# A change to a kernel

A Trainium2 kernel in raw Bass. Each change is traced through the code before it is run; then its result is given, and at the end why.

## The inputs

The reference program's inputs, by name, type and shape:

~~~text
x: float32 [16, 256, 256]
ctx_768: float32 [16, 120, 192]
mask_BxS_bf1: bool [16, 256]
mask_BxS2_bf1: bool [16, 120]
L0_xattn_Wq: float32 [256, 512]
L0_xattn_Wk: float32 [192, 512]
L0_xattn_Wv: float32 [192, 512]
L0_xattn_Wo: float32 [512, 256]
L0_xattn_bo: float32 [256]
L0_ffn_weight: float32 [256, 256]
L0_ffn_bias: float32 [256]
L1_xattn_w_q: float32 [256, 256]
L1_xattn_b_q: float32 [256]
L1_xattn_w_k: float32 [192, 256]
L1_xattn_b_k: float32 [256]
L1_xattn_w_v: float32 [192, 256]
L1_xattn_b_v: float32 [256]
L1_xattn_w_o: float32 [256, 256]
L1_xattn_b_o: float32 [256]
L1_ffn_gate_w: float32 [16, 256]
L1_ffn_expert_w: float32 [16, 256, 256]
L1_ffn_expert_b: float32 [16, 256]
L2_xattn_Wq: float32 [256, 1024]
L2_xattn_Wk: float32 [192, 1024]
L2_xattn_Wv: float32 [192, 1024]
L2_xattn_Wout: float32 [1024, 256]
L2_xattn_bout: float32 [256]
L2_ffn_ternary_weight: int32 [256, 256]
L2_ffn_bias: float32 [256]
L2_ffn_act_scale: float32 []
L3_xattn_Wq: float32 [256, 128]
L3_xattn_Wk: float32 [192, 128]
L3_xattn_Wv: float32 [192, 256]
L3_xattn_W_film_in: float32 [256, 512]
L3_xattn_b_film_in: float32 [512]
L3_xattn_W_film_out: float32 [256, 512]
L3_xattn_b_film_out: float32 [512]
L3_xattn_g_norm_in: float32 [256]
L3_xattn_b_norm_in: float32 [256]
L3_xattn_g_norm_out: float32 [256]
L3_xattn_b_norm_out: float32 [256]
L3_xattn_g_ffn: float32 [256]
L3_xattn_b_ffn: float32 [256]
L3_xattn_W1: float32 [256, 1024]
L3_xattn_b1: float32 [1024]
L3_xattn_W2: float32 [1024, 256]
L3_xattn_b2: float32 [256]
L3_xattn_log_dt: float32 [256]
L3_xattn_A_re: float32 [256, 64]
L3_xattn_A_im: float32 [256, 64]
L3_xattn_C_re: float32 [256, 64]
L3_xattn_C_im: float32 [256, 64]
L3_xattn_D_skip: float32 [256]
L3_xattn_mod_gate: float32 []
L3_ffn_Wr: float32 [8, 256]
L3_ffn_Wqkv: float32 [8, 256, 384]
L3_ffn_Wo: float32 [8, 128, 256]
~~~

## The kernel

This version passes the check below. Parts that the changes do not touch are left out, as marked.

~~~python
from contextlib import ExitStack
import numpy as np
import concourse.bass as bass
from concourse import mybir
F32 = mybir.dt.float32
BF16 = mybir.dt.bfloat16
F32R = mybir.dt.float32r
I32 = mybir.dt.int32
U32 = mybir.dt.uint32
U8 = mybir.dt.uint8
ALU = mybir.AluOpType
ACT = mybir.ActivationFunctionType
AX = mybir.AxisListType
P = 128
B, S, D = 16, 256, 256
NCTX, DC = 120, 192
# ... lines 17 to 19 left out
CP = DC // 2
# ... lines 21 to 31 left out
        self.sem, self.base = sem, 0
    def count(self, n):
        return self.base + n + 1
class Chain:
    def __init__(self, eng, sem):
        self.eng, self.sem, self.n = eng, sem, 0
# ... lines 38 to 41 left out
    def restart_always(self):
        self.eng.sem_clear(self.sem)
        self.n = 0
# ... lines 45 to 82 left out
        self.psum = ctx.enter_context(nc.psum_tensor("psum", [P, 8, 512], F32))
# ... lines 84 to 140 left out
def place_states(nc, w, ctx):
    w.held["states"] = ctx.enter_context(nc.sbuf_tensor("ssm_states", [P, len(STATE_PARTS), HALF_D], F32))
def place_powers(nc, w, ctx):
    w.held["powers"] = ctx.enter_context(nc.sbuf_tensor("powers", [P, DK, TILES * P], F32))
    w.held["spare"] = ctx.enter_context(nc.sbuf_tensor("spare", [P, SPARE], F32))
def state(w, name, upto=None):
    first = STATE_AT[name]
    if upto is None:
# ... lines 149 to 281 left out
def attention_and_int8_stage(nc, w, ctx):
# ... lines 283 to 297 left out
    ctx_t = sb("ctx_t", [CP, 2, B, NCTX])
    ctx_b = sb("ctx_b", [CP, 2, NCTX])
# ... lines 300 to 329 left out
    sig = w.counter
# ... lines 331 to 333 left out
    ctx_copied, k_psum, k_ready, v_psum, v_ready = (
        sig(n) for n in ("ctx_copied", "k_psum", "k_ready", "v_psum", "v_ready"))
    xn_ready, xn_t_psum, xn_t_ready = sig("xn_ready"), sig("xn_t_psum"), sig("xn_t_ready")
    q_psum, q_ready = sig("q_psum"), sig("q_ready")
    scores_psum, shifted, exped = sig("scores_psum"), sig("shifted"), sig("exped")
# ... lines 339 to 365 left out
    with nc.allow_non_contiguous_dma(reason="rows of a weight for each part"), nc.Block() as block:
        @block.sync
        def _(sp):
# ... lines 369 to 372 left out
            ctx_rows = io["ctx_t"].rearrange("(k p) b j -> p k b j", p=CP)
            for k in range(2):
                sp.dma_start(ctx_t[:, k, 0:FIRST_CTX, :], ctx_rows[:, k, 0:FIRST_CTX, :]).then_inc(keys_loaded.sem, 16)
# ... lines 376 to 383 left out
            for k in range(2):
                sp.dma_start(ctx_t[:, k, FIRST_CTX:B, :], ctx_rows[:, k, FIRST_CTX:B, :]).then_inc(ctx_loaded.sem, 16)
# ... lines 386 to 392 left out
        def _(pool):
            chain = Chain(pool, w.chains["pool"])
            def turn(t, s, batch, exists):
                if s == 0:
                    chain.restart_always()
                if s == 0 and exists(4):
                    if exists(2):
                        pool.wait_ge(v_psum.sem, v_psum.count(batch + 1))
                    pool.tensor_copy(ctx_b[:, :, :], ctx_t[:, :, batch + 2, :]).then_inc(ctx_copied.sem, 1)
# ... lines 402 to 426 left out
            chain.restart_always()
        @block.vector
        def _(dve):
# ... lines 430 to 450 left out
            def turn(t, s, batch, exists):
                if s == 0:
                    chain.restart_always()
# ... lines 454 to 512 left out
            chain.restart_always()
# ... lines 514 to 565 left out
        def _(pe):
# ... lines 567 to 576 left out
            def turn(t, s, batch, exists):
# ... lines 578 to 604 left out
                if s == 0 and exists(4):
                    pe.wait_ge(ctx_copied.sem, ctx_copied.count(batch + 2))
                    for m in range(parts):
                        for k in range(2):
                            last = pe.matmul(w.psum[:, k_bank, m * NCTX:(m + 1) * NCTX],
                                             wk[:, k, m * P:(m + 1) * P], ctx_b[:, k, :],
                                             start=(k == 0), stop=(k == 1))
                    last.then_inc(k_psum.sem, 1)
                if s == 1 and exists(3):
                    for k in range(2):
                        last = pe.matmul(w.psum[0:NCTX, v_bank, 0:inner], ctx_b[:, k, :], wv[:, k, :],
# ... lines 616 to 664 left out
    w.advance(**{name: B for name in ("ctx_copied", "k_psum", "k_ready", "v_psum", "v_ready")})
# ... lines 666 to 672 left out
def narrow_heads_stage(tag, q_w, k_w, v_w, o_w, o_b, q_b, k_b, v_b):
# ... lines 674 to 681 left out
    def place(nc, w, ctx):
# ... lines 683 to 690 left out
        ctx_t = sb("ctx_t", [CP, 2, B, NCTX])
        bq = sb("bq", [P, parts])
        bk = sb("bk", [P, parts])
        w.held[tag] = (wq, wk, wv, wo, bo, bv, ctx_t, bq, bk, 16 * 9)
    def issue(sp, w):
        io = w.io
        wq, wk, wv, wo, bo, bv, ctx_t, bq, bk, _ = w.held[tag]
# ... lines 698 to 706 left out
        sp.dma_start(ctx_t[:, :, :, :],
                     io["ctx_t"].rearrange("(k p) b j -> p k b j", p=CP)).then_inc(loaded.sem, 16)
    def stage(nc, w, ctx):
        def sb(name, shape, dt=F32):
            return ctx.enter_context(nc.sbuf_tensor(f"{tag}_{name}", shape, dt))
        wq, wk, wv, wo, bo, bv, ctx_t, bq, bk, all_loaded = w.held[tag]
# ... lines 713 to 718 left out
        ctx_b = sb("ctx_b", [CP, 2, NCTX])
# ... lines 720 to 732 left out
        sig = w.counter
        ctx_copied, k_psum, k_ready, v_psum, v_ready = (
            sig(n) for n in ("ctx_copied", "k_psum", "k_ready", "v_psum", "v_ready"))
        xn_ready, xn_t_psum, xn_t_ready = sig("xn_ready"), sig("xn_t_psum"), sig("xn_t_ready")
        q_psum, q_ready = sig("q_psum"), sig("q_ready")
        scores_psum, shifted, exped = sig("scores_psum"), sig("shifted"), sig("exped")
# ... lines 739 to 763 left out
        with nc.Block() as block:
# ... lines 765 to 768 left out
            def _(pool):
# ... lines 770 to 772 left out
                def turn(t, s, batch, exists):
                    if s == 0:
                        chain.restart_always()
                    if s == 1 and exists(3):
                        if exists(1):
                            pool.wait_ge(v_psum.sem, v_psum.count(batch + 1))
                        pool.tensor_copy(ctx_b[:, :, :], ctx_t[:, :, batch + 2, :]).then_inc(ctx_copied.sem, 1)
# ... lines 780 to 800 left out
                chain.restart_always()
            @block.vector
            def _(dve):
# ... lines 804 to 822 left out
                def turn(t, s, batch, exists):
                    if s == 0:
                        chain.restart_always()
# ... lines 826 to 850 left out
                chain.restart_always()
# ... lines 852 to 907 left out
            def _(pe):
# ... lines 909 to 916 left out
                def turn(t, s, batch, exists):
# ... lines 918 to 942 left out
                    if s == 1 and exists(3):
                        pe.wait_ge(ctx_copied.sem, ctx_copied.count(batch + 2))
                        if exists(1):
                            pe.wait_ge(prob_t_ready.sem, prob_t_ready.count((t + 1) * groups + 1))
                        for m in range(parts):
                            for k in range(2):
                                last = pe.matmul(kv_cols[:, m * NCTX:(m + 1) * NCTX], wk[:, k, m * P:(m + 1) * P],
                                                 ctx_b[:, k, :], start=(k == 0), stop=(k == 1))
                        last.then_inc(k_psum.sem, 1)
                    if s == 0 and exists(2):
                        if exists(1):
                            pe.wait_ge(prob_t_ready.sem, prob_t_ready.count((t + 1) * groups + 1))
                        for k in range(2):
                            last = pe.matmul(kv_cols[0:NCTX, :], ctx_b[:, k, :], wv[:, k, :], start=(k == 0),
# ... lines 957 to 1010 left out
        w.advance(**{name: B for name in ("ctx_copied", "k_psum", "k_ready", "v_psum", "v_ready")})
# ... lines 1012 to 1021 left out
def place_experts(nc, w, ctx):
    w.held["experts"] = ctx.enter_context(nc.sbuf_tensor("moe_we", [P, DK, EXPERTS, D], F32))
# ... lines 1024 to 1070 left out
def experts_stage(nc, w, ctx):
# ... lines 1072 to 1090 left out
    sig = w.counter
# ... lines 1092 to 1098 left out
    with nc.Block() as block:
        @block.gpsimd
        def _(pool):
# ... lines 1102 to 1108 left out
            with pool.Fori(0, B) as i:
                chain.restart_always()
                for s in range(LANES):
                    prepare(i * LANES + s + 1, 1 - s)
            chain.restart_always()
        @block.vector
        def _(dve):
# ... lines 1116 to 1167 left out
            chain.restart_always()
            with dve.Fori(0, B - 1) as i:
                chain.restart_always()
                for s in range(LANES):
                    tile(i * LANES + s, s, True)
            chain.restart_always()
            for s in range(LANES):
                tile(TILES - LANES + s, s, s == 0)
            chain.restart_always()
# ... lines 1177 to 1248 left out
def global_attention_stage(nc, w, ctx):
# ... lines 1250 to 1265 left out
    ctx_room = sb("ctx_t", [P, 2, KEYS])
    ctx_t = ctx_room[0:CP, :, :]
# ... lines 1268 to 1285 left out
    sig = w.counter
# ... lines 1287 to 1292 left out
    scores_psum, bias_ready, exped = sig("scores_psum"), sig("shifted"), sig("exped")
# ... lines 1294 to 1311 left out
    with nc.Block() as block:
        @block.sync
        def _(sp):
            sp.dma_start(ctx_t[:, :, :], io["ctx_t"].rearrange("(k p) b j -> p k (b j)", p=CP)
# ... lines 1316 to 1323 left out
        def _(pool):
            chain = Chain(pool, w.chains["pool"])
            chain.restart_always()
# ... lines 1327 to 1335 left out
            chain.restart_always()
        @block.vector
        def _(dve):
            chain = Chain(dve, w.chains["dve"])
            chain.restart_always()
# ... lines 1341 to 1364 left out
            chain.restart_always()
# ... lines 1366 to 1391 left out
        def _(pe):
            for i in range(B):
# ... lines 1394 to 1401 left out
                if i in KEYS_BEHIND:
# ... lines 1403 to 1406 left out
                    for k in range(2):
                        last = pe.matmul(w.psum[:, c, 0:chunk], wk[:, k, :], ctx_t[:, k, c * chunk:(c + 1) * chunk],
# ... lines 1409 to 1423 left out
    with nc.Block() as block:
# ... lines 1425 to 1441 left out
        def _(pool):
            chain = Chain(pool, w.chains["pool"])
            chain.restart_always()
# ... lines 1445 to 1454 left out
            chain.restart_always()
            far_powers(pool, w, chain, ctx_room)
            chain.restart_always()
        @block.vector
        def _(dve):
# ... lines 1460 to 1495 left out
            def head(h, first, last):
                chain.restart_always()
# ... lines 1498 to 1525 left out
            chain.restart_always()
# ... lines 1527 to 1533 left out
            chain.restart_always()
# ... lines 1535 to 1595 left out
        def _(pe):
# ... lines 1597 to 1602 left out
            def keys(h, c, free):
                if c == 0:
                    pe.wait_ge(kv_loaded.sem, kv_loaded.base + 32 * h + 32)
                if free is not None:
                    pe.wait_ge(exped.sem, exped.count(free + c))
                for k in range(2):
                    last = pe.matmul(w.psum[:, c, 0:chunk], wk[:, k, :], ctx_t[:, k, c * chunk:(c + 1) * chunk],
                                     start=(k == 0), stop=(k == 1))
                last.then_inc(k_psum.sem, 1)
            def values(h, s, bank):
                for e, a in enumerate(shares[s]):
                    for k in range(2):
                        last = pe.matmul(w.psum[:, bank, e * dim:(e + 1) * dim], ctx_t[:, k, a * P:(a + 1) * P],
# ... lines 1616 to 1622 left out
            def scores(n, par, j, new_keys=None, fresh=False):
# ... lines 1624 to 1626 left out
                for c in range(chunks):
                    if new_keys is not None and j == 0:
# ... lines 1629 to 1740 left out
def ternary_and_spectrum_stage(nc, w, ctx):
# ... lines 1742 to 1761 left out
    sig = w.counter
# ... lines 1763 to 1778 left out
    with nc.allow_non_contiguous_dma(reason="biases by partition"), nc.Block() as block:
# ... lines 1780 to 1790 left out
        def _(pool):
            chain = Chain(pool, w.chains["pool"])
            chain.restart_always()
# ... lines 1794 to 1810 left out
        def _(dve):
            chain = Chain(dve, w.chains["dve"])
            chain.restart_always()
# ... lines 1814 to 1951 left out
def place_selective(nc, w, ctx):
# ... lines 1953 to 1956 left out
    w.held["selective"] = {
# ... lines 1958 to 1964 left out
        "vision_u8": keep("vision_u8", [P, B, NCTX], U8), "ctx_t": keep("ctx_t", [CP, 2, B, NCTX])}
def issue_selective(sp, w):
# ... lines 1967 to 1970 left out
    sp.dma_start(held["ctx_t"][:, :, :, :],
                 io["ctx_t"].rearrange("(k p) b j -> p k b j", p=CP)).then_inc(loaded.sem, 16)
# ... lines 1973 to 1986 left out
def selective_stage(nc, w, ctx):
# ... lines 1988 to 1994 left out
    text_u8, vision_u8, ctx_t, g_ffn, b_ffn = (held[n] for n in ("text_u8", "vision_u8", "ctx_t", "g_ffn", "b_ffn"))
# ... lines 1996 to 2005 left out
        return flat.rearrange(f"p ({' '.join(names)}) -> p {' '.join(names)}",
                              **{c: n for c, n in zip(names[1:], shape[2:])})
    rows_high = sb("rows_high", [2, D], F32R)
    row_parts = sb("row_parts", [P, D], F32R)
    is_low = sb("is_low", [2, 1])
    ones_r = sb("ones_r", [P, P], F32R)
    text = sb("text", [P, TILES])
    vision = sb("vision", [P, B, NCTX])
    ctx_b = sb("ctx_b", [CP, 2, NCTX])
    k_t = sb("k_t", [P, NCTX])
    wv_t = sb("wv_t", [P, DK, 2, CP])
    v_film = sb("v_film", [CP, 2, 4 * D])
    ctx_film = [sb(f"ctx_film{n}", [NCTX + 1, 4 * D]) for n in range(2)]
    q_t = sb("q_t", [P, LANES, P])
    top = sb("top", [P, heads, LANES])
    best = sb("best", [P, heads, LANES, 8])
    total = sb("total", [P, heads, LANES])
    mean = sb("mean", [P, LANES, NCTX])
    mean_t = sb("mean_t", [NCTX + 1, LANES, P])
    hid = reused(0, [P, HT, LANES, P])
    film = hid.rearrange("p (n k x) l t -> p n k (x l t)", n=2, k=DK)
    u_in = [reused(0, [P, LANES, D]) for _ in range(2)]
    scale_out = [reused(0, [P, LANES, D]) for _ in range(2)]
    prod = [reused(1, [P, DK, D]) for _ in range(4)]
    spectrum = reused(1, [P, 2 * DK, D])
    shift_out = reused(1, [P, LANES, D])
    xl = [reused(2, [P, LANES, D]) for _ in range(2)]
    xt_base = [reused(2, [P, LANES, D]) for _ in range(2)]
    mods_in = reused(2, [P, LANES, 2 * D])
    score = reused(2, [P, heads, LANES, NCTX])
    rest = reused(2, [P, heads, LANES, NCTX])
    y = reused(2, [P, LANES, D])
    xt = reused(2, [P, LANES, D])
    h = reused(2, [P, LANES, D])
    h_t = reused(2, [P, DK, LANES, P])
    xl_t = reused(2, [P, DK, LANES, P])
    norms = {half: (sb(f"stats_{half}", [P, LANES, 6]), sb(f"mean_var_{half}", [P, LANES, 2]),
                    sb(f"rstd_{half}", [P, LANES]), sb(f"offset_{half}", [P, LANES])) for half in "ab"}
    rstd_of_normed = [sb(f"rstd_of_normed{n}", [P, LANES]) for n in range(2)]
    minus_one = sb("minus_one", [P, LANES])
    sig = w.counter
    loaded, late_loaded = sig("selective_loaded"), sig("late_weights_loaded")
    all_loaded = 16 * 16
    rows_ready, b1_psum, w1_ready = sig("rows_ready"), sig("b1_psum"), sig("w1_ready")
    film_loaded, v_psum, v_ready = sig("rest_loaded"), sig("v_psum"), sig("v_ready")
    all_film_loaded = film_loaded.base + 16 * 8
    once = ("ctx_copied", "kv_ready", "kv_copied", "xl_ready", "xl_t_psum", "xl_t_ready", "q_psum", "q_ready",
            "scores_half", "scores_psum", "scores_kept", "struck", "exped", "mean_ready", "mean_t_psum", "mean_t_ready",
            "stats_a", "rstd_a", "rstd_normed", "u_base", "yn_ready", "film_in_psum", "film_in_ready", "film_out_psum", "film_out_ready", "u_ready", "base_ready",
            "y_psum", "xt_made", "h_ready", "h_t_psum", "h_t_ready", "ffn_psum", "ffn_kept", "x_biased", "x_updated")
    twice = ("ctx_film_psum", "ctx_film_ready", "freq_psum", "spec_ready", "stats_b", "rstd_b")
    four_times = ("hid_psum", "hid_ready")
    def need(eng, name, n):
# ... lines 2059 to 2067 stand in the diff
        for n in range(B - 4, B + 1):
            iteration((n + 3, (n + 3) % 2) if n + 3 < B else None, (n + 2, n % 2) if n + 2 < B else None,
                      (n + 1, (n + 1) % 2) if n + 1 < B else None, (n, n % 2) if n < B else None, n - 1)
    def scale_rows(pool, chain, half, n):
        _, mean_var, r, offset = norms[half]
        need(pool, f"stats_{half}", n)
        pool.tensor_tensor(offset[:, :], mean_var[:, :, 0], minus_one[:, :], ALU.mult)
        chain.link(pool.tensor_tensor(r[:, :], mean_var[:, :, 1], w.eps[:, :], ALU.add))
        chain.link(pool.tensor_tensor(r[:, :], r[:, :], w.neg_half[:, :], ALU.pow))
        pool.tensor_tensor(offset[:, :], offset[:, :], r[:, :], ALU.mult).then_inc(sig(f"rstd_{half}").sem, 1)
    def scale_normed_rows(pool, chain, p):
        _, mean_var, r, _ = norms["a"]
        r2 = rstd_of_normed[p][:, :]
        chain.link(pool.tensor_tensor(r2, mean_var[:, :, 1], r[:, :], ALU.mult))
        chain.link(pool.tensor_tensor(r2, r2, r[:, :], ALU.mult))
        chain.link(pool.tensor_tensor(r2, r2, w.eps[:, :], ALU.add))
        pool.tensor_tensor(r2, r2, w.neg_half[:, :], ALU.pow).then_inc(sig("rstd_normed").sem, 1)
    def both_tiles(i):
        return w.x_res[:, bass.ds(i * LANES, LANES), :]
    with nc.Block() as block:
        @block.sync
        def _(sp):
            io = w.io
            for n, end in enumerate(("in", "out")):
                sp.dma_start(film[:, n, :, :], io[f"L3_xattn_W_film_{end}"].rearrange("(k p) n -> p k n", p=P)
                             ).then_inc(film_loaded.sem, 16)
                for p in range(2):
                    sp.dma_start(ctx_film[p][NCTX:NCTX + 1, FILM_AT[f"film_{end}"]],
                                 io[f"L3_xattn_b_film_{end}"].partition_broadcast(1)).then_inc(film_loaded.sem, 16)
            for s in range(LANES):
                sp.dma_start(mean_t[NCTX:NCTX + 1, s, :], io["upto"][0:1, :]).then_inc(film_loaded.sem, 16)
        @block.gpsimd
# ... lines 2100 to 2109 stand in the diff
                if done is not None:
                    scale_rows(pool, chain, "b", 2 * done + 1)
                if M:
                    i, p = M
                    need(pool, "xl_ready", i - 1)
                    scale_rows(pool, chain, "a", i)
                    need(pool, "u_base", i - 2)
                    scale_normed_rows(pool, chain, p)
                if now:
                    i, p = now
                    scale_rows(pool, chain, "b", 2 * i)
                    need(pool, "xl_ready", i)
                    pool.tensor_tensor(both_tiles(i), both_tiles(i),
                                       rows["b_norm_out"][:, :].unsqueeze(1).to_broadcast([P, LANES, D]),
                                       ALU.add).then_inc(sig("x_biased").sem, 1)
                if F:
                    i, p = F
                    need(pool, "u_base", i)
                    need(pool, "film_in_ready", i)
                    chain.link(pool.tensor_tensor(u_in[p], u_in[p], mods_in[:, :, 0:D], ALU.mult))
                    pool.tensor_tensor(u_in[p], u_in[p], mods_in[:, :, D:2 * D],
                                       ALU.add).then_inc(sig("u_ready").sem, 1)
                    need(pool, "film_out_ready", i)
                    need(pool, "xt_made", i - 2)
                    pool.tensor_tensor(xt_base[p], xl[p], shift_out, ALU.add).then_inc(sig("base_ready").sem, 1)
            over_iterations(pool, iteration)
            chain.restart_always()
        @block.vector
        def _(dve):
            chain = Chain(dve, w.chains["dve"])
            link = chain.link
# ... lines 2141 to 2147 stand in the diff
            def prepare_bias():
                dve.tensor_scalar(is_low[:, :], w.ident[0:2, 1:2], -1.0, None, ALU.mult)
                dve.tensor_copy(ones_r[:, :], w.ones[:, :])
                dve.memset(row_parts[:, :].bitcast(F32), 0.0)
                link(dve.tensor_copy(rows_high[:, :], bias_rows[:, :]))
                dve.scalar_tensor_tensor(row_parts[0:2, :], rows_high[:, :].bitcast(F32), is_low[:, :],
                                         bias_rows[:, :], ALU.mult, ALU.add).then_inc(rows_ready.sem, 1)
                skip = rows["D_skip"][:, :].unsqueeze(1).to_broadcast([P, DK, D])
                dve.tensor_tensor(by_cos[:, :, :], by_cos[:, :, :], skip, ALU.add)
                link(dve.tensor_tensor(by_last[:, :, :], by_last[:, :, :], skip, ALU.add))
            def scale_w1():
                dve.wait_ge(b1_psum.sem, b1_psum.count(0))
                dve.tensor_tensor(b1[:, :], b1[:, :], w.psum[:, 7, 0:HT], ALU.add)
                for k in range(DK):
                    ins = dve.tensor_scalar(w1[:, k, :], w1[:, k, :], g_ffn[:, k:k + 1], None, ALU.mult)
                ins.then_inc(w1_ready.sem, 1)
            def stats(half, n, x):
                st, mean_var, _, _ = norms[half]
                for s in range(LANES):
                    ins = dve.bn_stats(st[:, s, :], x(s))
                link(ins)
                for s in range(LANES):
                    ins = dve.bn_aggr(mean_var[:, s, :], st[:, s, :])
                link(ins)
                dve.engine_nop().then_inc(sig(f"stats_{half}").sem, 1)
            def x_tile(i):
                return lambda s: w.x_res[:, i * LANES + s, :]
            def choose(i):
                lanes = [(hd, s) for hd in range(heads) for s in range(LANES)]
                for turn in range(top_k // 8):
                    src = score if turn == 0 else rest
                    for hd, s in lanes:
                        ins = dve.max(best[:, hd, s, :], src[:, hd, s, :])
                    link(ins)
                    for hd, s in lanes:
                        ins = dve.match_replace(rest[:, hd, s, :], best[:, hd, s, :], src[:, hd, s, :], STRUCK)
                    link(ins)
                    if turn == 0:
                        link(dve.tensor_scalar(top[:, :, :], best[:, :, :, 0], -scale, None, ALU.mult))
                        dve.engine_nop().then_inc(sig("struck").sem, 1)
            def average(i):
                need(dve, "exped", i)
                link(dve.scalar_tensor_tensor(score, rest, STRUCK, score, ALU.is_equal, ALU.mult))
                link(dve.tensor_reduce(total[:, :, :], score, AX.X, ALU.add))
                link(dve.reciprocal(total[:, :, :], total[:, :, :]))
                link(dve.tensor_tensor(total[:, :, :], total[:, :, :],
                                       text[:, bass.ds(i * LANES, LANES)].unsqueeze(1)
                                       .to_broadcast([P, heads, LANES]), ALU.mult))
                need(dve, "mean_t_psum", i - 1)
                for s in range(LANES):
                    ins = dve.tensor_scalar(mean[:, s, :], score[:, 0, s, :], total[:, 0, s:s + 1], None, ALU.mult)
                link(ins)
                for hd in range(1, heads):
                    for s in range(LANES):
                        ins = dve.scalar_tensor_tensor(mean[:, s, :], score[:, hd, s, :], total[:, hd, s:s + 1],
                                                       mean[:, s, :], ALU.mult, ALU.add)
                    link(ins)
                dve.engine_nop().then_inc(sig("mean_ready").sem, 1)
            def iteration(M, T, F, now, done):
                chain.restart_always()
                x_cos = w.psum[:, 4, :].rearrange("p (k d) -> p k d", d=D)
                x_sin = w.psum[:, 5, :].rearrange("p (k d) -> p k d", d=D)
                if done is not None:
                    need(dve, "ffn_psum", done)
                    link(dve.tensor_tensor(xt, w.psum[:, 4:6, 0:D], xt, ALU.add))
                    dve.engine_nop().then_inc(sig("ffn_kept").sem, 1)
                    stats("b", 2 * done + 1, lambda s: xt[:, s, :])
                if M:
# ... lines 2216 to 2221 stand in the diff
                    need(dve, "y_psum", i - 1)
                    dve.tensor_tensor(prod[0], x_cos, by_cos[:, :, :], ALU.mult)
                    dve.tensor_tensor(prod[2], x_cos, by_sin[:, :, :], ALU.mult)
                    need(dve, "freq_psum", 2 * i + 1)
                    link(dve.tensor_tensor(prod[1], x_sin, by_sin[:, :, :], ALU.mult))
                    dve.tensor_tensor(spectrum[:, 0:DK, :], prod[0], prod[1],
                                      ALU.subtract).then_inc(sig("spec_ready").sem, 1)
                    link(dve.tensor_tensor(prod[3], x_sin, by_last[:, :, :], ALU.mult))
                    dve.tensor_tensor(spectrum[:, DK:2 * DK, :], prod[2], prod[3],
                                      ALU.add).then_inc(sig("spec_ready").sem, 1)
                if T:
                    i, p = T
                    need(dve, "freq_psum", 2 * (i - 2) + 1)
                    need(dve, "xl_ready", i)
                    need(dve, "rstd_normed", i)
                    for s in range(LANES):
                        ins = dve.scalar_tensor_tensor(u_in[p][:, s, :], xl[p][:, s, :], rstd_of_normed[p][:, s:s + 1],
                                                       rows["g_norm_in"][:, :], ALU.mult, ALU.mult)
# ... lines 2240 to 2245 stand in the diff
                                           ALU.mult))
                    need(dve, "x_biased", done)
                    dve.tensor_tensor(both_tiles(done), both_tiles(done), y, ALU.add).then_inc(sig("x_updated").sem, 1)
                if now:
                    i, p = now
                    need(dve, "film_out_ready", i)
                    need(dve, "y_psum", i)
                    link(dve.tensor_tensor(xt, w.psum[:, 6:8, 0:D], scale_out[p], ALU.mult))
                    need(dve, "base_ready", i)
                    link(dve.tensor_tensor(xt, xt, xt_base[p], ALU.add))
                    dve.engine_nop().then_inc(sig("xt_made").sem, 1)
                    stats("b", 2 * i, lambda s: xt[:, s, :])
                if T:
                    i, p = T
                    need(dve, "scores_psum", i)
                    places = [P, 2, heads, NCTX]
                    link(dve.tensor_tensor(score.rearrange("p (k h) l j -> p k (h l) j", k=2),
                                           w.psum[:, 0:2, 0:4 * NCTX].rearrange("p k (x j) -> p k x j", j=NCTX),
                                           vision[:, i, :].unsqueeze(1).unsqueeze(1).to_broadcast(places), ALU.add))
# ... lines 2265 to 2275 stand in the diff
        def _(act):
            act.wait_ge(loaded.sem, all_loaded)
            def keep_v_film():
                act.wait_ge(v_psum.sem, v_psum.count(0))
                act.activation(wv_t[:, :, :, :], w.psum[:, 6, 0:DK * 2 * CP]
                               .rearrange("p (c k m) -> p c k m", c=DK, m=CP), ACT.Copy).then_inc(v_ready.sem, 1)
                for n in range(2):
                    for k in range(2):
                        act.wait_ge(v_psum.sem, v_psum.count(1 + 2 * n + k))
                        act.activation(v_film[:, k, n * 2 * D:(n + 1) * 2 * D], w.psum[0:CP, 4 + 2 * n + k, :],
                                       ACT.Copy).then_inc(v_ready.sem, 1)
            def keep_ctx_film(i, p, n):
                need(act, "ctx_film_psum", 2 * i + n)
                act.activation(ctx_film[p][0:NCTX, n * 2 * D:(n + 1) * 2 * D], w.psum[0:NCTX, 4 + n, :],
                               ACT.Copy).then_inc(sig("ctx_film_ready").sem, 1)
            def normalise(half, x, to):
                _, _, r, offset = norms[half]
                for s in range(LANES):
                    ins = act.activation(to[:, s, :], x(s), ACT.Identity, scale=r[:, s:s + 1], bias=offset[:, s:s + 1])
                return ins
            def iteration(M, T, F, now, done):
                if T:
                    i, p = T
                    need(act, "rstd_a", i)
                    need(act, "base_ready", i - 2)
                    normalise("a", lambda s: w.x_res[:, i * LANES + s, :], xl[p]).then_inc(sig("xl_ready").sem, 1)
                    need(act, "kv_ready", i)
                    act.activation(k_t[:, :], w.psum[:, 0, 0:NCTX], ACT.Copy).then_inc(sig("kv_copied").sem, 1)
                if F:
                    i, p = F
                    need(act, "mean_t_psum", i)
                    act.activation(mean_t[0:NCTX, :, :], w.psum[0:NCTX, 1, 0:LANES * P].rearrange(
                        "p (l t) -> p l t", t=P), ACT.Copy).then_inc(sig("mean_t_ready").sem, 1)
                if done is not None:
                    need(act, "rstd_b", 2 * done + 1)
                    normalise("b", lambda s: xt[:, s, :], y).then_inc(sig("yn_ready").sem, 1)
                if T:
                    i, p = T
                    need(act, "xl_t_psum", i)
                    act.activation(xl_t, w.psum[:, 1, :].rearrange("p (k l t) -> p k l t", k=DK, t=P),
                                   ACT.Copy).then_inc(sig("xl_t_ready").sem, 1)
                if T:
                    i, p = T
                    need(act, "q_psum", i)
                    act.activation(q_t[:, :, :], w.psum[:, 1, 0:LANES * P].rearrange("p (l t) -> p l t", t=P),
                                   ACT.Copy).then_inc(sig("q_ready").sem, 1)
                if T and isinstance(T[0], int) and T[0] == 0:
                    keep_v_film()
                if F:
                    i, p = F
                    need(act, "film_in_psum", i)
                    need(act, "u_ready", i - 1)
# ... lines 2328 to 2352 left out
                if now:
                    i, p = now
                    for c in range(4):
                        need(act, "hid_psum", i * 4 + c)
                        for m in range(2):
                            j = 2 * c + m
                            ins = act.activation(hid[:, j, :, :], w.psum[:, 4 + c, m * D:(m + 1) * D]
                                                 .rearrange("p (l t) -> p l t", t=P),
                                                 ACT.Gelu, bias=b1[:, j:j + 1])
                        ins.then_inc(sig("hid_ready").sem, 1)
                if F:
                    i, p = F
                    need(act, "film_out_psum", i)
                    need(act, "xt_made", i - 2)
                    act.activation(scale_out[p], w.psum[:, 2:4, 0:D], ACT.Identity, scale=gate[:, 0:1],
                                   bias=w.ones[:, 0:1])
                    need(act, "base_ready", i - 1)
                    act.activation(shift_out, w.psum[:, 2:4, D:2 * D], ACT.Copy,
                                   scale=gate[:, 0:1]).then_inc(sig("film_out_ready").sem, 1)
            over_iterations(act, iteration)
        @block.tensor
        def _(pe):
            pe.wait_ge(loaded.sem, all_loaded)
            def shift_b1():
                pe.wait_ge(late_loaded.sem, 16 * 4)
                for j in range(HT):
                    for k in range(DK):
                        last = pe.matmul(w.psum[:, 7, j:j + 1], w1[:, k, j * P:(j + 1) * P], b_ffn[:, k:k + 1],
                                         start=(k == 0), stop=(k == DK - 1))
                last.then_inc(b1_psum.sem, 1)
            def films(i, p, name):
                for s in range(LANES):
                    last = pe.matmul(w.psum[:, 2 + s, :], mean_t[:, s, :], ctx_film[p][:, FILM_AT[name]],
                                     start=True, stop=True)
                last.then_inc(sig(f"{name}_psum").sem, 1)
            def values_by_film():
                pe.wait_ge(film_loaded.sem, all_film_loaded)
                for c in range(DK):
                    for k in range(2):
                        at = (c * 2 + k) * CP
                        last = pe.transpose(w.psum[:, 6, at:at + CP], wv[:, k, c * P:(c + 1) * P], w.ident[0:CP, 0:CP])
                last.then_inc(v_psum.sem, 1)
                pe.wait_ge(v_ready.sem, v_ready.count(0))
                for n in range(2):
                    for k in range(2):
                        for c in range(DK):
                            last = pe.matmul(w.psum[0:CP, 4 + 2 * n + k, :], wv_t[:, c, k, :], film[:, n, c, :],
                                             start=(c == 0), stop=(c == DK - 1))
                        last.then_inc(v_psum.sem, 1)
                pe.wait_ge(v_ready.sem, v_ready.count(4))
            def ctx_by_film(i, n):
                for k in range(2):
                    last = pe.matmul(w.psum[0:NCTX, 4 + n, :], ctx_b[:, k, :], v_film[:, k, n * 2 * D:(n + 1) * 2 * D],
# ... lines 2406 to 2413 stand in the diff
                    need(pe, "ctx_copied", i)
                    for k in range(2):
                        last = pe.matmul(w.psum[:, 0, 0:NCTX], wk[:, k, :], ctx_b[:, k, :], start=(k == 0), stop=(k == 1))
                    last.then_inc(sig("kv_ready").sem, 1)
                if F:
                    i, p = F
                    need(pe, "mean_ready", i)
                    for s in range(LANES):
                        last = pe.transpose(w.psum[0:NCTX, 1, s * P:(s + 1) * P], mean[:, s, :], w.ident[:, :])
                    last.then_inc(sig("mean_t_psum").sem, 1)
                if now:
# ... lines 2425 to 2432 stand in the diff
                                             forward[:, s, f * P:(f + 1) * P], u_in[p][:, s, :],
                                             start=(s == 0), stop=(s == LANES - 1))
                        if f % 2 == 1:
                            last.then_inc(sig("freq_psum").sem, 1)
                if F:
                    need(pe, "mean_t_ready", F[0])
                if T:
                    i, p = T
                    need(pe, "kv_copied", i)
                    need(pe, "xl_ready", i)
                    for k in range(DK):
                        for s in range(LANES):
                            at = (k * LANES + s) * P
                            last = pe.transpose(w.psum[:, 1, at:at + P], xl[p][:, s, k * P:(k + 1) * P],
                                                w.ident[:, :])
                    last.then_inc(sig("xl_t_psum").sem, 1)
                if T:
                    i, p = T
                    need(pe, "xl_t_ready", i)
                    for k in range(DK):
                        last = pe.matmul(w.psum[:, 1, 0:LANES * P], wq[:, k, :], xl_t[:, k, :, :],
                                         start=(k == 0), stop=(k == DK - 1))
# ... lines 2455 to 2460 stand in the diff
                        for s in range(LANES):
                            last = pe.matmul(w.psum[:, 6 + s, 0:D], backward[:, f, s, :],
                                             spectrum[:, f, :], start=(f == 0), stop=(f == 3))
                    last.then_inc(sig("y_psum").sem, 1)
                if T:
                    i, p = T
                    need(pe, "q_ready", i)
                    for odd in range(2):
                        if odd:
                            need(pe, "scores_half", i)
                        for s in range(LANES):
                            for hd in (odd, 2 + odd):
                                part = slice(hd * dim, (hd + 1) * dim)
                                at = (odd * LANES + s) * NCTX
                                last = pe.matmul(w.psum[:, hd // 2, at:at + NCTX], q_t[part, s, :], k_t[part, :],
                                                 start=True, stop=True)
# ... lines 2477 to 2482 stand in the diff
                    need(pe, "ctx_film_ready", 2 * i + 1)
                    films(i, p, "film_in")
                if T and isinstance(T[0], int) and T[0] == 0:
                    values_by_film()
                if T:
                    ctx_by_film(T[0], 0)
                if now:
                    i, p = now
                    need(pe, "h_ready", i)
                    for k in range(DK):
                        for s in range(LANES):
                            at = (k * LANES + s) * P
                            last = pe.transpose(w.psum[:, 7, at:at + P], h[:, s, k * P:(k + 1) * P], w.ident[:, :])
                    last.then_inc(sig("h_t_psum").sem, 1)
                if T:
                    ctx_by_film(T[0], 1)
                if now:
                    i, p = now
                    need(pe, "h_t_ready", i)
                    for c in range(4):
                        if T and c < 2:
                            need(pe, "ctx_film_ready", 2 * T[0] + c)
                        for m in range(2):
                            j = 2 * c + m
                            for k in range(DK):
                                last = pe.matmul(w.psum[:, 4 + c, m * D:(m + 1) * D],
                                                 w1[:, k, j * P:(j + 1) * P], h_t[:, k, :, :],
                                                 start=(k == 0), stop=(k == DK - 1))
                        last.then_inc(sig("hid_psum").sem, 1)
                if F:
                    i, p = F
                    need(pe, "film_in_ready", i)
                    films(i, p, "film_out")
                if now:
                    i, p = now
                    need(pe, "hid_ready", i * 4 + 1)
                    if isinstance(i, int) and i == 0:
                        pe.wait_ge(rows_ready.sem, rows_ready.count(0))
                    for s in range(LANES):
                        pe.matmul(w.psum[:, 4 + s, 0:D], ones_r[:, :], row_parts[:, :], start=True, stop=False)
                    for j in range(HT):
                        if j % 2 == 0 and j >= 4:
                            need(pe, "hid_ready", i * 4 + j // 2)
                        for s in range(LANES):
                            last = pe.matmul(w.psum[:, 4 + s, 0:D], hid[:, j, s, :], w2[:, j, :],
                                             start=False, stop=(j == HT - 1))
                    last.then_inc(sig("ffn_psum").sem, 1)
            over_iterations(pe, iteration)
    w.advance(**{name: B for name in once})
    w.advance(**{name: 2 * B for name in twice})
    w.advance(**{name: 4 * B for name in four_times})
    w.advance(rows_ready=1, b1_psum=1, w1_ready=1, v_psum=5, v_ready=5)
    film_loaded.base = all_film_loaded
def chosen_attention_stage(nc, w, ctx):
# ... lines 2537 to 2579 left out
    sig = w.counter
# ... lines 2581 to 2589 left out
    def need(eng, name, n):
        if n >= 0:
            eng.wait_ge(sig(name).sem, sig(name).count(n))
# ... lines 2593 to 2598 left out
    with nc.Block() as block:
# ... lines 2600 to 2619 left out
        def _(pool):
            chain = Chain(pool, w.chains["pool"])
            chain.restart_always()
# ... lines 2623 to 2638 left out
            chain.restart_always()
        @block.vector
        def _(dve):
            chain = Chain(dve, w.chains["dve"])
            chain.restart_always()
# ... lines 2644 to 2745 left out
            chain.restart_always()
# ... lines 2747 to 2824 left out
                last.then_inc(sig("scores_psum").sem, 1)
# ... lines 2826 to 2973 left out
def lay_out(inputs):
# ... lines 2975 to 2982 left out
    arrays["ctx_t"] = np.ascontiguousarray(np.transpose(array("ctx_768"), (2, 0, 1)))
# ... lines 2984 to 3010 left out
~~~

## The check

Each version is built for the chip and then run in the instruction-level simulator with its race detector on. The run must end, and the outputs must be finite and agree with the reference within bounds. A version can fail by a data race, a semaphore race, a deadlock, NaN or inf, wrong values, a read of memory that it has not written, or a refusal by the build. The simulator fills memory that was never written with NaN and refuses most reads of bytes that still belong to an earlier tile. The race detector takes semaphore waits and drains, with what follows from them, as order. Queue order serves between TensorE's matmuls and transposes, except in the row-tile case below; on another engine it does not order a compute instruction's write after an earlier compute instruction's read, whatever the distance. It also counts as data races, when nothing orders them, two engines on one PSUM bank and 32-partition quadrant, reads included; two matmuls from different row tiles of one tiling mode into one bank and quadrant; and two Pool instructions in which different Q7 cores both read or both write the same 16 partitions, the cores being counted from each operand's start partition. A wait on an engine's compute instruction covers its earlier compute instructions. Most reads of SBUF or PSUM bytes last written under another tensor's name are refused, padding included.

## Change 1, to the kernel above

~~~diff
--- before.py
+++ after.py
@@ -2059,9 +2059,13 @@
         if not (isinstance(n, int) and n < 0):
             eng.wait_ge(sig(name).sem, sig(name).count(n))
     def over_iterations(eng, iteration):
-        for n in range(-3, 2):
-            iteration((n + 3, (n + 3) % 2), (n + 2, n % 2) if n >= -2 else None, (n + 1, (n + 1) % 2) if n >= -1 else None,
-                      (n, n % 2) if n >= 0 else None, n - 1 if n >= 1 else None)
+        iteration((0, 0), None, None, None, None)
+        iteration((1, 1), (0, 0), None, None, None)
+        iteration((2, 0), (1, 1), None, None, None)
+        iteration(None, None, (0, 0), None, None)
+        iteration((3, 1), (2, 0), None, (0, 0), None)
+        iteration(None, None, (1, 1), None, None)
+        iteration((4, 0), (3, 1), (2, 0), (1, 1), 0)
         with eng.Fori(1, B // 2 - 2) as t:
             iteration((2 * t + 3, 1), (2 * t + 2, 0), (2 * t + 1, 1), (2 * t, 0), 2 * t - 1)
             iteration((2 * t + 4, 0), (2 * t + 3, 1), (2 * t + 2, 0), (2 * t + 1, 1), 2 * t)
@@ -2100,10 +2104,11 @@
         def _(pool):
             chain = Chain(pool, w.chains["pool"])
             pool.wait_ge(loaded.sem, all_loaded)
+            pool.tensor_copy(ctx_b[:, :, :], ctx_t[:, :, 0, :]).then_inc(sig("ctx_copied").sem, 1)
             chain.link(pool.memset(minus_one[:, :], -1.0))
             def iteration(M, T, F, now, done):
                 chain.restart_always()
-                if T:
+                if T and not (isinstance(T[0], int) and T[0] == 0):
                     i, p = T
                     need(pool, "ctx_film_psum", 2 * i - 1)
                     pool.tensor_copy(ctx_b[:, :, :], ctx_t[:, :, i, :]).then_inc(sig("ctx_copied").sem, 1)
@@ -2141,7 +2146,6 @@
             def prepare_rows():
                 dve.wait_ge(loaded.sem, all_loaded)
                 dve.tensor_copy(text[:, :], text_u8[:, :])
-                chain.restart_always()
                 link(dve.tensor_scalar(vision[:, :, :], vision_u8[:, :, :], -1.0, 3.0e38, ALU.add, ALU.mult))
                 link(dve.tensor_scalar(vision[:, :, :], vision[:, :, :], 3.0e38, None, ALU.mult))
                 link(dve.tensor_scalar(text[:, :], text[:, :], 1.0 / heads, None, ALU.mult))
@@ -2216,6 +2220,8 @@
                     i, p = M
                     need(dve, "rstd_normed", i - 1)
                     stats("a", i, x_tile(i))
+                    if isinstance(i, int) and i == 0:
+                        prepare_rows()
                 if now:
                     i, p = now
                     need(dve, "freq_psum", 2 * i)
@@ -2240,6 +2246,8 @@
                     link(ins)
                     dve.tensor_tensor(u_in[p], u_in[p], rows["b_norm_in"][:, :].unsqueeze(1).to_broadcast([P, LANES, D]),
                                       ALU.add).then_inc(sig("u_base").sem, 1)
+                    if isinstance(i, int) and i == 0:
+                        prepare_bias()
                 if done is not None:
                     need(dve, "yn_ready", done)
                     link(dve.tensor_tensor(y, y, rows["g_norm_out"][:, :].unsqueeze(1).to_broadcast([P, LANES, D]),
@@ -2265,11 +2273,8 @@
                     dve.engine_nop().then_inc(sig("scores_kept").sem, 1)
                     choose(i)
                     average(i)
-                if T and isinstance(T[0], int) and T[0] == 0:
-                    prepare_bias()
                 if T and isinstance(T[0], int) and T[0] == 1:
                     scale_w1()
-            prepare_rows()
             over_iterations(dve, iteration)
             chain.restart_always()
         @block.scalar
@@ -2406,8 +2411,6 @@
                                      start=(k == 0), stop=(k == 1))
                 last.then_inc(sig("ctx_film_psum").sem, 1)
             def iteration(M, T, F, now, done):
-                if T and isinstance(T[0], int) and T[0] == 1:
-                    shift_b1()
                 if T:
                     i, p = T
                     need(pe, "scores_kept", i - 1)
@@ -2425,8 +2428,6 @@
                     i, p = now
                     need(pe, "u_ready", i)
                     need(pe, "ffn_kept", i - 1)
-                    if isinstance(i, int) and i == 0:
-                        pe.wait_ge(w1_ready.sem, w1_ready.count(0))
                     for f in range(4):
                         for s in range(LANES):
                             last = pe.matmul(w.psum[:, 4 + f // 2, (f % 2) * D:(f % 2 + 1) * D],
@@ -2455,6 +2456,8 @@
                     last.then_inc(sig("q_psum").sem, 1)
                 if now:
                     i, p = now
+                    if isinstance(i, int) and i == 0:
+                        pe.wait_ge(w1_ready.sem, w1_ready.count(0))
                     for f in range(4):
                         if f % 2 == 0:
                             need(pe, "spec_ready", 2 * i + f // 2)
@@ -2477,6 +2480,8 @@
                         if not odd:
                             last.then_inc(sig("scores_half").sem, 1)
                     last.then_inc(sig("scores_psum").sem, 1)
+                if T and isinstance(T[0], int) and T[0] == 1:
+                    shift_b1()
                 if F:
                     i, p = F
                     need(pe, "film_out_ready", i - 1)
~~~

### Trace

1. The hunks, in order.
 - `over_iterations`: the five-trip lead-in becomes seven literal calls. F0 and F1 get calls of their own, after T1 and after (M3, T2, now0). This touches Pool, DVE, ACT and PE, every parity buffer and PSUM banks 0 to 7.
 - Pool: the copy of `ctx_t[:, :, 0, :]` into `ctx_b`, with its `ctx_copied` increment, moves ahead of the iterations. The T0 copy is skipped.
 - DVE `prepare_rows`: one chain restart is removed (`text`, `vision`). The call moves behind `stats("a", 0)`.
 - DVE `prepare_bias`: moves from the end of T0 to just after `u_base` 0 (`is_low`, `ones_r`, `row_parts`, `rows_high`, `by_cos`, `by_last`).
 - PE `shift_b1` (bank 7, `late_loaded`, `b1_psum`): moves from the head of the T1 call to just after T1's scores.
 - PE wait on `w1_ready`: moves from before the frequency matmuls (banks 4, 5) to before the y matmuls (banks 6, 7).

2. Pool copy. Does it read `ctx_t` too early? It follows `pool.wait_ge(loaded.sem, all_loaded)`. It gives `ctx_copied` its first increment, the one that PE's `need(pe, "ctx_copied", 0)` expects. T1 still waits for `ctx_film_psum` index 1 and adds the second increment. The neighbouring memset writes `minus_one`, which is other memory, and both operands of the copy start at partition 0. Closed.

3. `prepare_rows`. DVE now runs `stats("a", 0, ...)` before it waits for `loaded`. Those stats read `w.x_res` and write `stats_a` and `mean_var_a`, none of which is a weight loaded here. The chain was restarted at the top of the call, and its counting continues through the added links. The copy to `text` is followed by linked vision operations, and a wait on a later DVE instruction covers the copy before `text` is scaled. `vision` is first read in T0, one call later. Closed.

4. `prepare_bias`. It runs after prepared rows and after the `loaded` wait. `is_low` is written two instructions before the linked `rows_high` copy, and that link covers it before `scalar_tensor_tensor` reads it. `by_cos` and `by_last` are first used in now0, behind the last link. PE waits for `rows_ready` before reading `row_parts`. Closed.

5. `shift_b1` at T1. Who last used bank 7? `values_by_film` in T0 wrote it and ACT read it. PE ended T0's function with `pe.wait_ge(v_ready.sem, v_ready.count(4))`, all five increments. The next reader is DVE's `scale_w1`, after `b1_psum`. PE then writes bank 4 and bank 5 through `ctx_by_film`, banks 1, 2 and 3 in F0, and banks 4 and 5 in now0's frequency matmuls. The first new write to banks 6 and 7 is y, which now stands behind `w1_ready`. The last of the scaling instructions carries that increment and so covers the bank 7 read. `w1` and `b1` are consumed only later. Closed.

6. Does the new order deadlock? In call 3, DVE's `average(1)` needs `mean_t_psum` index 0, which PE issues only in call 4. PE must leave call 3 first. Its waits there are `scores_kept` 0, `ctx_copied` 1, `kv_copied` 1, `xl_ready` 1, `xl_t_ready` 1, `q_ready` 1, `scores_half` 1's gate and `late_loaded`. The printed line increments `scores_half` and then waits `need(pe, "scores_half", i)`, which PE satisfies itself. None depends on `average(1)`. PE reaches F0, whose `mean_ready` 0 came from T0, so DVE is released. In call 5, PE's now0 needs `u_ready` 0, given by Pool's F0 in call 4. ACT's T2 needs `base_ready` 0, given by the same F0. No cycle appears in the printed lines. The ACT lines 2328 to 2352 are left out, so this covers only the printed part.

7. Banks 4 and 5 in call 3. `ctx_by_film(1, 0)` overwrites bank 4, which ACT read for `ctx_film` 0. Formerly F0's `need(pe, "ctx_film_ready", 2 * i + 1)` stood before it in the same call, and F0 is no longer there. Does another wait cover it? PE waits for `q_ready` 1. If `keep_ctx_film` for T0 sits in ACT's call 2, `q_ready` 1 comes from a later ACT instruction and covers it. The call to `keep_ctx_film` is in a left-out line, so this is not relied on.

8. Bank 1 across the new boundary between call 3 and call 4. T1's scores are written by `pe.matmul(w.psum[:, hd // 2, at:at + NCTX], ...)`. With four heads, heads 2 and 3 go to bank 1, columns 0 to 479 (`at` is 0, 120, 240, 360). DVE takes them out with `w.psum[:, 0:2, 0:4 * NCTX]` after `scores_psum` 1, and signals `scores_kept` 1.

9. What does PE do after T1's scores? It runs `shift_b1` (waits `late_loaded`, writes bank 7), `ctx_by_film(1, 0)` and `ctx_by_film(1, 1)` (no wait). Call 4 is `iteration(None, None, (0, 0), None, None)`. `if T:` is false, so `need(pe, "scores_kept", i - 1)` is not executed. `if F:` gives `need(pe, "mean_ready", 0)` and then `pe.transpose(w.psum[0:NCTX, 1, s * P:(s + 1) * P], mean[:, s, :], ...)`, columns 0 to 255 of bank 1, partitions 0 to 119.

10. Could `mean_ready` 0 imply that DVE has read T1's scores? It is incremented at the end of `average(0)`, in DVE's call 2. The read of T1's scores is in call 3, later in DVE's program. So the wait is met before that read. `late_loaded` comes from DMAs and says nothing about DVE. The first PE wait on `scores_kept` 1 is in call 5's T2 block, after the transposes.

11. Is there an order the other way, with DVE's read forced before PE? DVE waits for `mean_t_psum` 0 only inside `average(1)`, after its read, and that wait orders the transposes before the rewriting of `mean`, not the read before the transposes. Before the change, F0's transposes came in T1's own call, behind `scores_kept` 0 and ahead of T1's scores, and `mean_t_ready` 0 stood before bank 1 was reused. The split put the transposes between the scores and their reader.

12. The two accesses share bytes as well as bank and quadrants. The Trainium skill's PSUM page states that a TensorE write beside a VectorE read of one bank and quadrant is a collision that the hardware neither arbitrates nor stalls. A similar placement arises at call 6: F1's transposes come after T2's scores, and F1's own block waits only for `mean_ready` 1 before them. Intervening now0 waits may cover T2's read, but call 4 has no such wait.

13. Ranking. The bank 1 race in call 4 is unordered on every schedule and is reached early. If timing lets the transposes win, T1's scores are also spoiled, but the race detector objects to the missing order itself. The other moved pieces close, except the hidden `keep_ctx_film` placement. The forecast is a data race between PE's F0 transposes into bank 1 and DVE's read of T1's scores.

Verdict before the run: it fails with a data race (chance of passing: 4 in 100).

### Result

The version failed with a data race.

~~~text
PsumBankConflict: PSUM bank conflict (core 0): PE WRITE(psum) and the earlier DVE READ(psum) both use PSUM bank 1, partitions 0-31, and nothing orders them: the earlier instruction is DVE instruction #5252 and engine PE is only synchronized with DVE instructions through #5243.
Prior Instruction I-15968 : DVE TensorTensor wait:S[scores_psum]>=1123 out=[dt.float32@spare_set+3072:[[7680, 128], [1, 960]]] in=[dt.float32@psum_set:[[4096, 128], [512, 2], [1, 480]], dt.float32@sel_vision_set+120:[[1920, 128], [0, 2], [0, 4], [1, 120]]] op=AluOpType.add  update:S[dve_chain]++1
Current Instruction I-17854 :  PE Matmult wait:S[mean_ready]>=1 out=[dt.float32@psum_set+512:[[4096, 120], [1, 128]]] in=[dt.float32@ident_set:[[128, 128], [1, 128]], dt.float32@sel_mean_set:[[240, 128], [1, 120]]] start_tensor_calc=True stop_tensor_calc=True is_transpose=True tile_size=(128, 128) tile_position=(0, 0) 
~~~

## Trying a fix

Steps 9 and 10 found it: I-17854, PE waiting `mean_ready` >= 1, is F0's transpose; I-15968, DVE after `scores_psum`, reads T1's scores in bank 1. PE knows DVE through #5243, before #5252. Calls 4 and 6 need `scores_kept` of `i + 1`; elsewhere that wait could deadlock.

~~~diff
--- before.py
+++ after.py
@@ -2422,4 +2422,6 @@
                     i, p = F
                     need(pe, "mean_ready", i)
+                    if now is None:
+                        need(pe, "scores_kept", i + 1)
                     for s in range(LANES):
                         last = pe.transpose(w.psum[0:NCTX, 1, s * P:(s + 1) * P], mean[:, s, :], w.ident[:, :])
~~~

DVE signals `scores_kept` 1 and 2 after its linked score reads and before `average` waits for `mean_t_psum`, so the waits order both reads before the transposes and close no cycle. `now` is None with F present only in calls 4 and 6, so the loop and the tail keep their waits. The main risk is a second fault around the left-out `keep_ctx_film` calls and bank 4; `q_ready` 1 likely covers that. Chance of passing: 86 in 100.

The patched version passed the check.

The pass confirms that ordering DVE's read of T1's scores before F0's transposes removes the race, and that the added waits deadlock nothing in simulation; the patched version was not run on a chip. It cures the fault. "Calls 4 and 6 need" is unproven for call 6: now0's waits may already cover F1, and no run tested it alone.

## Why change 1 failed

The deciding rule is the one that step 12 takes from the PSUM page: a TensorE write and a VectorE read on one bank and quadrant need an order between them, and the chip supplies none. Before the change, F0 stood in T1's own call, behind `scores_kept` 0 and ahead of T1's scores, so these transposes never followed unread scores. Chip: not run.

The trace in hindsight. Steps 8 to 11 decided it. Step 4 is false where it says `is_low` is written "two instructions before the linked `rows_high` copy". It is three before: `is_low`, the `ones_r` copy, the memset, then the linked copy. The conclusion stands.
Step 7 left the bank 4 doubt open on a left-out `keep_ctx_film` call. The patched version keeps that order and passed, so the simulator finds no race there; the lines that would show which wait covers bank 4 are left out. Step 6 also covered printed lines only; the pass shows no deadlock in simulation. Step 12's F1 doubt was not tested: the patched version gates F1 as well, so no run shows whether the now0 waits would have sufficed.

To carry over. When a pipeline's lead-in is split into calls that lack a stage, list the waits inside that stage's `if` block. Check that each later write to the same PSUM bank and quadrant is still ordered after the last reader, directly or through other waits. A signal that the reader's engine gave before that read does not order it.
